# A change to a kernel

A Trainium2 kernel in Tile for eight cores. Each change is traced through the code before it is run; then its result is given, and at the end why.

## The reference

~~~python
import numpy as np
import jax
import jax.numpy as jnp
def _softmax(x, axis=-1):
    return jax.nn.softmax(x, axis=axis)
def _gelu(x):
    return jax.nn.gelu(x, approximate=True)
def _silu(x):
    return jax.nn.silu(x)
def _sigmoid(x):
    return jax.nn.sigmoid(x)
def _layernorm(x, axis=-1, eps=1e-05):
    m = jnp.mean(x, axis=axis, keepdims=True)
    v = jnp.var(x, axis=axis, keepdims=True)
    return (x - m) / jnp.sqrt(v + eps)
def _scatter_add(tgt, idx, src, axis=0):
    return tgt.at[idx].add(src)
def _segment_sum(src, seg, n):
    return jax.ops.segment_sum(src, seg, n)
kernel_name = 'mk_sandwich_d1_jaxref_r8_e9c993'
def setup_float32(seed: int=0):
    np.random.seed(seed)
    _w = jnp.asarray
    def _L0_attn_setup():
        import jax, jax.numpy as jnp
        import numpy as np
        B, T, C = (2, 256, 128)
        LAT = 32
        N_HEAD = 16
        HEAD_DIM = C // N_HEAD
        SCALE = 1.0 / np.sqrt(HEAD_DIM).astype(np.float32)
        key = jax.random.key(0)
        ks = jax.random.split(key, 9)
        s_in = 0.02
        return {'x': jax.random.normal(ks[0], (B, T, C), dtype=jnp.float32), 'wq_lat': jax.random.normal(ks[1], (C, LAT), dtype=jnp.float32) * s_in, 'wk_lat': jax.random.normal(ks[2], (C, LAT), dtype=jnp.float32) * s_in, 'wv_lat': jax.random.normal(ks[3], (C, LAT), dtype=jnp.float32) * s_in, 'wq_heads': jax.random.normal(ks[4], (LAT, C), dtype=jnp.float32) * s_in, 'wk_heads': jax.random.normal(ks[5], (LAT, C), dtype=jnp.float32) * s_in, 'wv_heads': jax.random.normal(ks[6], (LAT, C), dtype=jnp.float32) * s_in, 'w_proj': jax.random.normal(ks[7], (C, C), dtype=jnp.float32) * s_in, 'b_proj': jnp.zeros((C,), dtype=jnp.float32)}
    _L0_attn_in = _L0_attn_setup()
    def _L0_ffn_setup():
        import jax, jax.numpy as jnp
        import numpy as np
        D = 128
        E = 12
        HS = 2 * D
        HR = 3 * D
        TAU = 1.5
        def _geglu(h):
            a, g = jnp.split(h, 2, axis=-1)
            return a * jax.nn.gelu(g, approximate=False)
        key = jax.random.key(0)
        ks = jax.random.split(key, 12)
        def xavier(k, shape):
            fan_in, fan_out = (shape[-2], shape[-1])
            lim = jnp.sqrt(6.0 / (fan_in + fan_out))
            return jax.random.uniform(k, shape, jnp.float32, -lim, lim)
        x = jax.random.normal(ks[0], (2, 128, D), jnp.float32)
        Ws1 = xavier(ks[1], (D, 2 * HS))
        bs1 = jnp.zeros((2 * HS,), jnp.float32)
        Ws2 = xavier(ks[2], (HS, D))
        bs2 = jnp.zeros((D,), jnp.float32)
        We1 = xavier(ks[3], (E, D, 2 * HR))
        be1 = jnp.zeros((E, 2 * HR), jnp.float32)
        We2 = xavier(ks[4], (E, HR, D))
        be2 = jnp.zeros((E, D), jnp.float32)
        Wr = xavier(ks[5], (D, E))
        br = jnp.zeros((E,), jnp.float32)
        return {'x': x, 'Ws1': Ws1, 'bs1': bs1, 'Ws2': Ws2, 'bs2': bs2, 'We1': We1, 'be1': be1, 'We2': We2, 'be2': be2, 'Wr': Wr, 'br': br}
    _L0_ffn_in = _L0_ffn_setup()
    _d = {'L0_attn_x': _L0_attn_in['x'], 'L0_attn_wq_lat': _L0_attn_in['wq_lat'], 'L0_attn_wk_lat': _L0_attn_in['wk_lat'], 'L0_attn_wv_lat': _L0_attn_in['wv_lat'], 'L0_attn_wq_heads': _L0_attn_in['wq_heads'], 'L0_attn_wk_heads': _L0_attn_in['wk_heads'], 'L0_attn_wv_heads': _L0_attn_in['wv_heads'], 'L0_attn_w_proj': _L0_attn_in['w_proj'], 'L0_attn_b_proj': _L0_attn_in['b_proj'], 'L0_ffn_Ws1': _L0_ffn_in['Ws1'], 'L0_ffn_bs1': _L0_ffn_in['bs1'], 'L0_ffn_Ws2': _L0_ffn_in['Ws2'], 'L0_ffn_bs2': _L0_ffn_in['bs2'], 'L0_ffn_We1': _L0_ffn_in['We1'], 'L0_ffn_be1': _L0_ffn_in['be1'], 'L0_ffn_We2': _L0_ffn_in['We2'], 'L0_ffn_be2': _L0_ffn_in['be2'], 'L0_ffn_Wr': _L0_ffn_in['Wr'], 'L0_ffn_br': _L0_ffn_in['br']}
    _x0 = _d['L0_attn_x']
    _d['L0_attn_x'] = jax.random.normal(jax.random.fold_in(jax.random.key(0), 1), (16, 512, 128), dtype=_x0.dtype)
    del _x0
    return _d
def reference_float32(L0_attn_x, L0_attn_wq_lat, L0_attn_wk_lat, L0_attn_wv_lat, L0_attn_wq_heads, L0_attn_wk_heads, L0_attn_wv_heads, L0_attn_w_proj, L0_attn_b_proj, L0_ffn_Ws1, L0_ffn_bs1, L0_ffn_Ws2, L0_ffn_bs2, L0_ffn_We1, L0_ffn_be1, L0_ffn_We2, L0_ffn_be2, L0_ffn_Wr, L0_ffn_br):
    def _L0_attn_ref(x, wq_lat, wk_lat, wv_lat, wq_heads, wk_heads, wv_heads, w_proj, b_proj):
        import jax, jax.numpy as jnp
        import numpy as np
        B, T, C = (2, 256, 128)
        LAT = 32
        N_HEAD = 16
        HEAD_DIM = C // N_HEAD
        SCALE = 1.0 / np.sqrt(HEAD_DIM).astype(np.float32)
        Bx, Tx, Cx = x.shape
        q = x @ wq_lat @ wq_heads
        k = x @ wk_lat @ wk_heads
        v = x @ wv_lat @ wv_heads
        q = q.reshape(Bx, Tx, N_HEAD, HEAD_DIM).transpose(0, 2, 1, 3)
        k = k.reshape(Bx, Tx, N_HEAD, HEAD_DIM).transpose(0, 2, 1, 3)
        v = v.reshape(Bx, Tx, N_HEAD, HEAD_DIM).transpose(0, 2, 1, 3)
        att = jnp.einsum('bhqd,bhkd->bhqk', q, k) * SCALE
        causal = jnp.tril(jnp.ones((Tx, Tx), dtype=bool))
        att = jnp.where(causal[None, None], att, -jnp.inf)
        att = jax.nn.softmax(att, axis=-1)
        y = jnp.einsum('bhqk,bhkd->bhqd', att, v)
        y = y.transpose(0, 2, 1, 3).reshape(Bx, Tx, Cx)
        return y @ w_proj + b_proj
    def _L0_ffn_ref(x, Ws1, bs1, Ws2, bs2, We1, be1, We2, be2, Wr, br):
        import jax, jax.numpy as jnp
        import numpy as np
        D = 128
        E = 12
        HS = 2 * D
        HR = 3 * D
        TAU = 1.5
        def _geglu(h):
            a, g = jnp.split(h, 2, axis=-1)
            return a * jax.nn.gelu(g, approximate=False)
        B, T, Dm = x.shape
        xf = x.reshape(-1, Dm)
        ys = _geglu(xf @ Ws1 + bs1) @ Ws2 + bs2
        logits = (xf @ Wr + br) / TAU
        top_val, top_idx = jax.lax.top_k(logits, 2)
        top_w = jax.nn.softmax(top_val, axis=-1)
        onehot = jax.nn.one_hot(top_idx, E, dtype=x.dtype)
        w = jnp.einsum('nke,nk->ne', onehot, top_w)
        h = jnp.einsum('nd,edh->enh', xf, We1) + be1[:, None, :]
        act = _geglu(h)
        yE = jnp.einsum('enh,ehd->end', act, We2) + be2[:, None, :]
        yr = jnp.einsum('end,ne->nd', yE, w)
        return (ys + yr).reshape(B, T, Dm)
    x = L0_attn_x
    x = x + _layernorm(_L0_attn_ref(_layernorm(x, axis=-1), L0_attn_wq_lat, L0_attn_wk_lat, L0_attn_wv_lat, L0_attn_wq_heads, L0_attn_wk_heads, L0_attn_wv_heads, L0_attn_w_proj, L0_attn_b_proj), axis=-1)
    x = x + _layernorm(_L0_ffn_ref(_layernorm(x, axis=-1), L0_ffn_Ws1, L0_ffn_bs1, L0_ffn_Ws2, L0_ffn_bs2, L0_ffn_We1, L0_ffn_be1, L0_ffn_We2, L0_ffn_be2, L0_ffn_Wr, L0_ffn_br), axis=-1)
    return x
_drawn_inputs = setup_float32
def setup_float32(seed=0):
    import zlib
    import numpy as np
    out = dict(_drawn_inputs(seed))
    spreads = {'L0_attn_b_proj': (0.0, 0.1),
     'L0_ffn_bs1': (0.0, 0.1),
     'L0_ffn_bs2': (0.0, 0.1),
     'L0_ffn_be1': (0.0, 0.1),
     'L0_ffn_be2': (0.0, 0.1),
     'L0_ffn_br': (0.0, 0.1)}
    factors = {'L0_attn_wq_lat': 8.0,
     'L0_attn_wk_lat': 8.0,
     'L0_attn_wv_lat': 4.041,
     'L0_attn_wq_heads': 8.0,
     'L0_attn_wk_heads': 8.0,
     'L0_attn_wv_heads': 3.88,
     'L0_attn_w_proj': 3.796}
    for name, (base, spread) in spreads.items():
        noise = np.random.default_rng([zlib.crc32(name.encode()), seed]).standard_normal(out[name].shape)
        drawn = base * np.exp(spread * noise) if base else spread * noise
        out[name] = jnp.asarray(drawn.astype(out[name].dtype))
    for name, factor in factors.items():
        out[name] = (out[name] * factor).astype(out[name].dtype)
    return out
def setup_inputs():
    return {k: jnp.asarray(v).astype(jnp.bfloat16) for k, v in setup_float32(0).items()}
def reference(**inputs):
    out = reference_float32(**{k: v.astype(jnp.float32) for k, v in inputs.items()})
    return jax.tree.map(lambda v: v.astype(jnp.bfloat16), out)
~~~

## The kernel

This version passes the check below. Parts that the changes do not touch are left out, as marked.

~~~python
from concourse.libnrt import PhysicalAddress, get_dma_mask_from_physical, logical_to_physical_core_id
import math
import concourse.bass as bass
import concourse.tile as tile
from concourse import mybir
BF = mybir.dt.bfloat16
F16 = mybir.dt.float16
F32 = mybir.dt.float32
U32 = mybir.dt.uint32
I16 = mybir.dt.int16
ACTF = mybir.ActivationFunctionType
ALU = mybir.AluOpType
AX = mybir.AxisListType
LIM = 1e26
RD = 4
NS = 1024
WIN = [min(512, NS // (r + 1)) for r in range(12)]
CAP = [320, 216, 170, 160, 148, 128, 112, 96, 88, 80, 72, 64]
ES = 768 + 384
ET = mybir.EngineType
def input_shard_spec():
    return {"L0_attn_x": (("core_a", "core_b", "hbm"), None, None)}
def kernel(tc, ins, outs):
    nc = tc.nc
    out = outs[0]
    V, G, S, T = nc.vector, nc.gpsimd, nc.scalar, nc.tensor
    SC = 1.0 / (8.0 ** 0.5)
    EPS = 1e-5
    with tc.sbuf_pool(name="const", bufs=1) as cp, tc.sbuf_pool(name="work", bufs=2) as wp, \
            tc.sbuf_pool(name="pp", bufs=6) as ppool, \
            tc.psum_pool(name="ps_m", bufs=2) as ps_m:
        cm_s, cm_y = tc.psum_pool(name="ps_s", bufs=2), tc.psum_pool(name="ps_y", bufs=1)
        ps_s, ps_y = cm_s.__enter__(), cm_y.__enter__()
        S.preload_act_table_set("natural_log_exp_and_others")
        x = cp.tile([128, 8, 128], BF, name="x")
        lat = cp.tile([128, 96], BF, name="lat")
        hd, hdv = cp.tile([64, 128], BF, name="hd"), cp.tile([32, 128], BF, name="hdv")
        hds = [hd, hd, hdv]
        xin = lambda b: ins["L0_attn_x"][b, :, :].rearrange("(h p t) c -> p h (t c)", h=2, t=2)
        xh = lambda b: x[:, 4 * b:4 * b + 4, :].rearrange("p (h t) c -> p h (t c)", h=2)
        nc.sync.dma_start(out=xh(0)[:, 0], in_=xin(0)[:, 0])
        ld = lambda e, i, n: (e.dma_start(out=lat[:, 32 * i:32 * i + 32], in_=ins[f"L0_attn_w{n}_lat"][:, :]),
                              e.dma_start(out=hd[32 * i:32 * i + 32, :] if i < 2 else hdv[:], in_=ins[f"L0_attn_w{n}_heads"][:, :]))
        ld(nc.scalar, 0, "q")
        ld(nc.sync, 1, "k")
        nc.sync.dma_start(out=xh(0)[:, 1], in_=xin(0)[:, 1])
        ld(nc.sync, 2, "v")
        nc.sync.dma_start(out=xh(1), in_=xin(1))
        wraw2 = cp.tile([128, 128], BF, name="wraw2")
        nc.sync.dma_start(out=wraw2[:], in_=ins["L0_attn_w_proj"][:, :])
        braw = cp.tile([128, 128], BF, name="braw")
        nc.sync.dma_start(out=braw[:], in_=ins["L0_attn_b_proj"][:].rearrange("(o c) -> o c", o=1).broadcast_to([128, 128]))
        wall = cp.tile([128, 12, ES], BF, name="wall")
        wflat = wall[:].rearrange("p e h -> p (e h)")
        wbr = wp.tile([128, 8, 512], BF, name="Pw")[:].rearrange("p a b -> p (a b)")
        wraw, brow = wbr[:, 0:524], wbr[:, 524:1048]
        bra = wp.tile([128, 2, 4, NS], F16, name="Poh", bufs=1)[:].rearrange("p a b c -> p (a b c)").bitcast(BF)
        brs = [bra[:, 2304 * i:2304 * i + 2304] for i in range(3)] + [wp.tile([128, 8, 512], BF, name="Pw")[:].rearrange("p a b -> p (a b)")[:, 0:2304]]
        be = ins["L0_ffn_be1"][:, :].rearrange("(o e) h -> o e h", o=1)
        one = lambda a: a.rearrange("(o c) -> o c", o=1)
        nc.sync.dma_start(out=wraw[0:127, 0:512], in_=ins["L0_ffn_Ws1"][0:127, :])
        nc.sync.dma_start(out=wraw[0:127, 512:524], in_=ins["L0_ffn_Wr"][0:127, :])
        nc.sync.dma_start(out=wraw[127:128, 0:512], in_=one(ins["L0_ffn_bs1"][:]))
        nc.sync.dma_start(out=wraw[127:128, 512:524], in_=one(ins["L0_ffn_br"][:]))
        nc.sync.dma_start(out=wall[127:128, :, 0:768], in_=be)
        ws2 = cp.tile([128, 2, 128], BF, name="ws2")
        nc.sync.dma_start(out=ws2[:], in_=ins["L0_ffn_Ws2"][:, :].rearrange("(k p) d -> p k d", p=128))
        b2 = cp.tile([128, 128], BF, name="b2")
        gT = [cp.tile([128, 512], BF, name=f"gT{b}") for b in range(2)]
        for e in range(0, 12, 3):
            nc.sync.dma_start(out=wall[0:127, e:e + 3, 0:768],
                              in_=ins["L0_ffn_We1"][e:e + 3, 0:127, :].rearrange("e p h -> p e h"))
        identb = cp.tile([128, 128], BF, name="identb")
        ident = cp.tile([128, 128], F16, name="ident")
        ones = cp.tile([128, 128], BF, name="ones")
        tri = cp.tile([128, 128], BF, name="tri")
        mq = cp.tile([128, 8], F32, name="mq")
        epsc = cp.tile([128, 1], F32, name="epsc")
        sums = cp.tile([128, 44], F32, name="sums")
        nhalf = cp.tile([128, 8], F32, name="nhalf")
        onesj = cp.tile([128, 4, 32], BF, name="onesj")
        wpe = cp.tile([128, 128], BF, name="wpe")
        u32 = lambda ap: ap.bitcast(U32)
        vp, xg = [], []
        for b in range(2):
            vp.append(cp.tile([128, 4, 4, 160], BF, name=f"vp{b}"))
            xg.append(cp.tile([128, NS + 512], F16, name=f"xg{b}"))
        man = tc.manual_schedule(engines={ET.PE, ET.Activation, ET.DVE})
        man.__enter__()
        V.memset(onesj[:], 0.0)
        V.memset(wpe[:], 0.0)
        G.memset(ones[:], 1.0)
        G.affine_select(out=identb[:], in_=ones[:], pattern=[[1, 128]], compare_op=ALU.is_equal, fill=0.0, base=0, channel_multiplier=-1)
        V.memset(epsc[:], EPS)
        V.memset(nhalf[:], -0.5)
        for j in range(4):
            V.memset(onesj[:, j, 8 * j:8 * j + 8], 1.0)
        V.memset(vp[0][:], 0.0)
        V.tensor_copy(out=ident[:], in_=identb[:])
        V.tensor_reduce(out=mq[:], in_=identb[:].rearrange("p (i j d) -> p j i d", i=2, j=8), axis=AX.XY, op=ALU.add)
        def warm(n):
            pm = ps_m.tile([128, 2, 128], F32, name="pm", tag="m")
            for _ in range(n):
                T.matmul(pm[:], lhsT=wpe[:], rhs=wpe[:].unsqueeze(1).broadcast_to([128, 2, 128]), start=True, stop=True)
        iota12 = cp.tile([128, 12], F32, name="iota12")
        iota_s = cp.tile([128, NS], F16, name="iota_s")
        info0 = cp.tile([128, 4], F32, name="info0")
        islot = cp.tile([128, 8], F32, name="islot")
        eoff = cp.tile([128, 12], F32, name="eoff")
        every = cp.tile([128, 2, 8, 512], BF, name="every")
        def late_consts():
            for t_ in brs:
                G.memset(u32(t_[96:128]), 0)
            G.memset(u32(b2[:]), 0)
            nc.sync.dma_start(out=b2[0:12, :], in_=ins["L0_ffn_be2"][:, :])
            nc.sync.dma_start(out=b2[12:13, :], in_=one(ins["L0_ffn_bs2"][:]))
            G.memset(u32(brow[96:128]), 0)
            G.affine_select(out=tri[:], in_=ones[:], pattern=[[1, 128]], compare_op=ALU.is_gt, fill=0.0, base=0, channel_multiplier=-1)
            G.iota(iota12[:], pattern=[[1, 12]], base=0, channel_multiplier=0, allow_small_or_imprecise_dtypes=True)
            G.iota(iota_s[:], pattern=[[1, NS]], base=0, channel_multiplier=0, allow_small_or_imprecise_dtypes=True)
            G.iota(islot[:], pattern=[[128, 8]], base=0, channel_multiplier=1, allow_small_or_imprecise_dtypes=True)
            G.iota(info0[:], pattern=[[128, 4]], base=0, channel_multiplier=1, allow_small_or_imprecise_dtypes=True)
            G.iota(eoff[:], pattern=[[ES, 12]], base=0, channel_multiplier=0, allow_small_or_imprecise_dtypes=True)
            brow_load()
            G.memset(nslots[:], float(NS))
            G.memset(ebase[:], math.exp(1 / 1.5))
            G.memset(mone[:], -1.0)
            for r in range(12):
                G.memset(caps[:, r:r + 1], float(CAP[r]))
            for b in range(2):
                G.memset(u32(gT[b][:]), 0)
                G.memset(u32(xg[b][:, NS:]), 0)
            for i, t_ in enumerate(brs):
                nc.sync.dma_start(out=t_[0:127].rearrange("p (e h) -> p e h", e=3), in_=ins["L0_ffn_We1"][3 * i:3 * i + 3, 127:128, :].rearrange("e p h -> p e h").broadcast_to([127, 3, 768]))
            for k in range(3):
                nc.sync.dma_start(out=wall[:, :, 768 + 128 * k:896 + 128 * k], in_=ins["L0_ffn_We2"][:, 128 * k:128 * k + 128, :].rearrange("e p d -> p e d"))
        def brow_load():
            nc.sync.dma_start(out=brow[0:127, 0:512], in_=ins["L0_ffn_Ws1"][127:128, :].broadcast_to([127, 512]))
            nc.sync.dma_start(out=brow[0:127, 512:524], in_=ins["L0_ffn_Wr"][127:128, :].broadcast_to([127, 12]))
        ws1 = cp.tile([128, 524], F16, name="ws1")
        wall16 = wflat.bitcast(F16).rearrange("p (e h) -> p e h", e=12)
        def fold_weights():
            V.tensor_tensor(out=ws1[:], in0=wraw, in1=brow, op=ALU.subtract)
            yield
            for i in range(12):
                V.tensor_tensor(out=wall16[:, i, 0:768], in0=wall[:, i, 0:768], in1=brs[i // 3].rearrange("p (e h) -> p e h", e=3)[:, i % 3], op=ALU.subtract)
                yield
        def drain(g):
            for _ in g:
                pass
        def ln_stats(src, n, tag, act=False):
            st = wp.tile([128, n, 6], F32, name="st", tag="st" + tag)
            mv = wp.tile([128, n, 2], F32, name="mv", tag="mv" + tag)
            rs = wp.tile([128, n], F32, name="rs", tag="rs" + tag)
            for t in range(n):
                V.bn_stats(out=st[:, t, :], in_=src(t))
            for t in range(n):
                V.bn_aggr(out=mv[:, t, :], in_=st[:, t, :])
            if act:
                S.activation(out=rs[:], in_=mv[:, :, 1], func=ACTF.Ln, bias=epsc[:])
                S.activation(out=rs[:], in_=rs[:], func=ACTF.Exp, scale=-0.5)
            else:
                V.tensor_scalar(out=rs[:], in0=mv[:, :, 1], scalar1=EPS, scalar2=None, op0=ALU.add)
                G.tensor_tensor(out=rs[:], in0=rs[:], in1=nhalf[:, 0:n], op=ALU.pow)
            return mv, rs
        def normalized(src, mv, rs, xn, t0, n):
            for t in range(n):
                V.tensor_scalar(out=xn[:, t0 + t, :], in0=src(t), scalar1=mv[:, t, 0:1], scalar2=rs[:, t:t + 1], op0=ALU.subtract, op1=ALU.mult)
        mine = cp.tile([128, 8, 128], BF, name="mine")
        x1 = cp.tile([128, 8, 128], F32, name="x1")
        wqkv = cp.tile([128, 384], F16, name="wqkv")
        def qkv_weights(i0, i1):
            rows = slice(32 * i0, 32 * i1)
            n = 32 * (i1 - i0)
            pt = ps_m.tile([96, 128], BF, name="pm", tag="m")
            T.transpose(pt[0:n], lat[:, rows], identb[:])
            latT = wp.tile([64, 128], BF, name="latT")
            V.tensor_copy(out=latT[0:n], in_=pt[0:n])
            yield
            pw = ps_s.tile([128, 2, 512], F32, name="s_ps") if i0 == 0 else ps_m.tile([128, 1, 512], F32, name="pm", tag="m")
            for i in range(i1 - i0):
                T.matmul(pw[:, i, 0:128], lhsT=latT[32 * i:32 * i + 32, :], rhs=hds[i0 + i][32 * i:32 * i + 32, :], start=True, stop=True, tile_position=(32 * i, 0))
            (S.copy if i0 == 0 else V.tensor_copy)(out=wqkv[:, 128 * i0:128 * i1].rearrange("p (a c) -> p a c", c=128), in_=pw[:, 0:i1 - i0, 0:128])
        def qkv(b, h, st):
            src = lambda t: x[:, 4 * b + 2 * h + t, :]
            first = b + h == 0
            mv, rs = ln_stats(src, 2, "a", act=first)
            yield
            xn = wp.tile([128, 2, 128], F16, name="xna")
            normalized(src, mv, rs, xn, 0, 2)
            yield
            pT = ps_m.tile([128, 2, 128], F16, name="pm", tag="m")
            for t in range(2):
                T.transpose(pT[:, t, :], xn[:, t, :], ident[:])
            xT = wp.tile([128, 256], F16, name="xTa")
            V.tensor_copy(out=xT[:].rearrange("c (p t) -> c p t", t=2), in_=pT[:].rearrange("c t p -> c p t"))
            yield
            if h == 0:
                st["qm"] = wp.tile([128, 8, 512], F16, name="qm")
                st["kT"] = wp.tile([128, 512], F16, name="kT")
            qs = slice(256 * h, 256 * h + 256)
            qm, kT = st["qm"], st["kT"]
            pk = ps_m.tile([128, 512], F32, name="pm", tag="m")
            T.matmul(pk[:, 0:256], lhsT=wqkv[:, 128:256], rhs=xT[:], start=True, stop=True)
            pq = ps_m.tile([128, 512], F32, name="pm", tag="m") if first else pk
            q0 = 0 if first else 256
            T.matmul(pq[:, q0:q0 + 256], lhsT=wqkv[:, 0:128], rhs=xT[:], start=True, stop=True)
            qT = wp.tile([128, 512], F16, name="qT", tag="qT", bufs=3)
            V.tensor_copy(out=kT[:, qs], in_=pk[:, 0:256])
            (S.copy if first else V.tensor_copy)(out=qT[:, 0:256], in_=pq[:, q0:q0 + 256])
            for j in (0, 1, 4, 5, 2, 3, 6, 7):
                V.tensor_scalar(out=qm[:, j, qs], in0=qT[:, 0:256], scalar1=mq[:, j:j + 1], scalar2=None, op0=ALU.mult)
            yield
            pv = ps_m.tile([128, 2, 128], F32, name="pm", tag="m")
            for t in range(2):
                T.matmul(pv[:, t, :], lhsT=xT[:, 128 * t:128 * t + 128], rhs=wqkv[:, 256:384], start=True, stop=True)
            V.tensor_copy(out=vp[b][:, 2 * h:2 * h + 2, :, :].rearrange("p t i (j e) -> p (t i) j e", e=40)[:, :, :, 0:8],
                          in_=pv[:].rearrange("p t (i j d) -> p (t i) j d", i=4, j=4))
        GROUPS = [[(j, 0, 256 * (j % 2), 0, 256) for j in jj] for jj in ((0, 1), (2, 3))]
        GROUPS += [[(j, 1, 128 * j, 128, 128) for j in range(4)]]
        GROUPS += [[(j, kb, 256 * kb, 256, 256) for kb in (0, 1)] for j in range(4)]
        GROUPS += [[(j, 2, 256 * (j % 2), 256, 256) for j in jj] for jj in ((0, 1), (2, 3))]
        GROUPS += [[(j, 3, 128 * j, 384, 128) for j in range(4)]]
        NG, NA = len(GROUPS), 3
        def s_mm(b, st, u):
            segs, sp = GROUPS[u // 2], u % 2
            s_ps = ps_s.tile([128, 2, 512], F32, name="s_ps")
            for (j, kb, co, q0, n) in segs:
                for s in range(2):
                    hs = slice(64 * s, 64 * s + 64)
                    T.matmul(s_ps[:, s, co:co + n], lhsT=st["kT"][hs, 128 * kb:128 * kb + 128],
                             rhs=st["qm"][hs, 4 * sp + j, q0:q0 + n], start=True, stop="MT" not in st, tile_position=(64 * s, 0))
                    if "MT" in st:
                        c = 2 * (4 * sp + j) + s
                        T.matmul(s_ps[:, s, co:co + n], lhsT=identb[:, c:c + 1].broadcast_to([128, 128]), rhs=st["MT"][:, q0:q0 + n], start=False, stop=True)
            st["s", u] = s_ps
        def softexp(b, st, u):
            segs = GROUPS[u // 2]
            P = ppool.tile([128, 2, 512], BF, name="P")
# ... lines 240 to 251 left out
        def pv_mm(b, st, gi, den):
            h = int(gi >= NA)
            if gi in (0, NA) and not den:
                st["YD", h] = ps_y.tile([128, 2, 256], F32, name="YD", tag=f"YD{h}")
# ... lines 256 to 259 left out
            for si, (j, kb, co, q0, n) in enumerate(GROUPS[gi]):
                for i in range(4):
                    lh = onesj[:, j, :] if den else vp[b][:, kb, i, 32 * j:32 * j + 32]
                    T.matmul(dst[32 * i:32 * i + 32, den, q0 - 256 * h:q0 - 256 * h + n], lhsT=lh, rhs=Ps[i % 2][:, i // 2, co:co + n],
                             start=(first and si == 0), stop=(last and si == len(GROUPS[gi]) - 1), tile_position=(0, 32 * i), skip_group_check=True)
        def normalize(b, st, h):
            yd = st["YD", h]
            lnd = wp.tile([128, 256], F32, name="lnd", tag="gel", bufs=3)
            rec = wp.tile([128, 256], F32, name="rec", tag="qT", bufs=3)
            S.activation(out=lnd[:], in_=yd[:, 1, :], func=ACTF.Ln)
            S.activation(out=rec[:], in_=lnd[:], func=ACTF.Exp, scale=-1.0, accum_out=None if "MT" in st else sums[:, 40 + 2 * b + h:41 + 2 * b + h])
            yT = wp.tile([128, 256], F16, name="yT")
            V.tensor_tensor(out=yT[:], in0=yd[:, 0, :], in1=rec[:], op=ALU.mult)
            st["yT", h] = yT
        ebase, mone = cp.tile([128, 4], F32, name="ebase"), cp.tile([128, 4], F32, name="mone")
        okd = cp.tile([128, 44], BF, name="okd")
        okc = cp.tile([1, 68], F32, name="okc")
        caps = cp.tile([1, 12], F32, name="caps")
        nslots = cp.tile([1, 2, 13], F32, name="nslots")
        def check_counts(b, regs):
            n = nslots[:, b]
            G.tensor_copy(out=n[:, 0:12], in_=regs[0:1, 1, :])
            d = wp.tile([1, 12], F32, name="dcount")
            G.tensor_tensor(out=d[:], in0=n[:, 1:13], in1=n[:, 0:12], op=ALU.subtract)
            G.tensor_tensor(out=d[:], in0=d[:], in1=caps[:], op=ALU.subtract)
            G.tensor_scalar(out=okc[:, 44 + 12 * b:56 + 12 * b], in0=d[:], scalar1=0.0, scalar2=128.0, op0=ALU.is_le, op1=ALU.mult)
        def unsafe():
            V.tensor_scalar(out=okd[:], in0=sums[:], scalar1=LIM, scalar2=None, op0=ALU.is_le)
            pz = ps_m.tile([1, 44], F32, name="pm", tag="m")
            T.matmul(pz[:], lhsT=ones[:, 0:1], rhs=okd[:], start=True, stop=True)
            V.tensor_copy(out=okc[:, 0:44], in_=pz[:])
            z = wp.tile([1, 2], F32, name="z")
            V.tensor_reduce(out=z[:, 0:1], in_=okc[:], axis=AX.X, op=ALU.min)
            fl = wp.tile([1, 2], I16, name="fl")
            V.tensor_scalar(out=fl[:, 0:1], in0=z[:, 0:1], scalar1=127.5, scalar2=None, op0=ALU.is_lt)
            return fl
        def everywhere(fl):
            _, v_ = nc.values_load_multi_w_load_instructions(fl[0:1, 0:1], engines=[ET.PE, ET.Activation, ET.DVE, ET.Pool, ET.SP], min_val=0, max_val=1,
                                                             skip_runtime_bounds_check_because="a comparison")
            return v_[0]
        def row_max(b, st):
            st["MT"] = wp.tile([128, 512], BF, name="MT", tag="qT", bufs=3)
            for qb in range(4):
                M = wp.tile([128, 128], BF, name="M", tag="Rv", bufs=1)
                V.memset(M[:], 0.0)
                for u in range(8):
                    s_ps = ps_s.tile([128, 2, 512], F32, name="s_ps")
# ... lines 307 to 309 left out
                    sc = wp.tile([128, 8, 512], BF, name="Pw")[:, 0:4, :].rearrange("p a b -> p (a b)").bitcast(F32).rearrange("p (s k) -> p s k", s=2)
# ... lines 311 to 313 left out
                pt = ps_m.tile([128, 128], BF, name="pm", tag="m")
                T.transpose(pt[:], M[:], identb[:])
                V.tensor_scalar(out=st["MT"][:, 128 * qb:128 * qb + 128], in0=pt[:], scalar1=-1.0, scalar2=None, op0=ALU.mult)
        wproj, bproj = cp.tile([128, 128], F16, name="wproj"), cp.tile([128, 128], F16, name="bproj")
        def center_proj():
            for raw, dst in ((wraw2, wproj), (braw, bproj)):
                m = wp.tile([128, 1], F32, name="cmean", bufs=2)
                V.tensor_reduce(out=m[:], in_=raw[:], axis=AX.X, op=ALU.add)
                V.tensor_scalar(out=m[:], in0=m[:], scalar1=1.0 / 128, scalar2=None, op0=ALU.mult)
                V.tensor_scalar(out=dst[:], in0=raw[:], scalar1=m[:], scalar2=None, op0=ALU.subtract)
        def post(b, st, h):
            yT = st["yT", h]
            pa = ps_m.tile([128, 2, 128], F32, name="pm", tag="m")
# ... lines 327 to 329 left out
            if h == 0:
                st["xn2"] = wp.tile([128, 4, 128], F16, name="xn2")
                st["xT2"] = wp.tile([128, 512], F16, name="xT2")
                st["mx"] = wp.tile([128, 4, 8], F32, name="mx")
                st["ix"] = wp.tile([128, 4, 8], U32, name="ix")
                st["sel2"] = wp.tile([128, 2, 4, 12], F32, name="sel2")
                st["sel"] = wp.tile([128, 4, 12], BF, name="sel")
# ... lines 337 to 348 left out
            pT = ps_m.tile([128, 2, 128], F16, name="pm", tag="m")
# ... lines 350 to 353 left out
            pl = ps_m.tile([128, 2, 12], F32, name="pm", tag="m")
# ... lines 355 to 357 left out
            lg = wp.tile([128, 2, 12], F32, name="lg")
# ... lines 359 to 364 left out
            ixf = wp.tile([128, 2, 2], F32, name="ixf")
# ... lines 366 to 369 left out
        def route(b, st):
            mx, sel2, sel = st["mx"], st["sel2"], st["sel"]
            pc = ps_m.tile([128, 5, 12], F32, name="pm", tag="m")
# ... lines 373 to 375 left out
            cnt = wp.tile([128, 5, 12], F32, name="cnt")
            V.tensor_copy(out=cnt[:], in_=pc[:])
            key = wp.tile([128, 12], F32, name="key")
            V.scalar_tensor_tensor(out=key[:], in0=cnt[:, 4, :], scalar=16.0, in1=iota12[:], op0=ALU.mult, op1=ALU.subtract)
            q12 = [128, 12, 12]
            cm = wp.tile([128, 2, 12, 12], F32, name="cm")
# ... lines 382 to 384 left out
            ro = wp.tile([128, 2, 12], F32, name="ro")
            V.tensor_reduce(out=ro[:], in_=cm[:], axis=AX.X, op=ALU.add)
            posE = wp.tile([128, 4, 12], F32, name="posE")
            V.tensor_tensor(out=posE[:], in0=cnt[:, 0:4, :], in1=ro[:, 1, :].unsqueeze(1).broadcast_to([128, 4, 12]), op=ALU.add)
            pp_ = wp.tile([128, 2, 4, 12], F32, name="pp_")
            V.tensor_tensor(out=pp_[:], in0=sel2[:], in1=posE[:].unsqueeze(1).broadcast_to([128, 2, 4, 12]), op=ALU.mult)
            pos = wp.tile([128, 2, 4], F32, name="pos")
            V.tensor_reduce(out=pos[:], in_=pp_[:], axis=AX.X, op=ALU.add)
            md = wp.tile([128, 3, 4], F32, name="md")
# ... lines 394 to 398 left out
            R = wp.tile([128, 12, 12], F32, name="R")
            V.tensor_tensor(out=R[:], in0=iota12[:].unsqueeze(2).broadcast_to(q12), in1=ro[:, 0, :].unsqueeze(1).broadcast_to(q12), op=ALU.is_equal)
            Rv = wp.tile([128, 2, 12, 12], F32, name="Rv", bufs=1)
            for k in range(2):
                V.tensor_tensor(out=Rv[:, k], in0=R[:], in1=(ro[:, 1, :] if k else eoff[:]).unsqueeze(1).broadcast_to(q12), op=ALU.mult)
            regs = wp.tile([128, 2, 12], F32, name="regs")
            V.tensor_reduce(out=regs[:], in_=Rv[:], axis=AX.X, op=ALU.add)
            ri = wp.tile([128, 2, 16], I16, name="ri")
# ... lines 407 to 410 left out
        def gates(st):
            mx, sel2 = st["mx"], st["sel2"]
            w2 = wp.tile([128, 2, 4], F32, name="w2")
            e_ = wp.tile([128, 4], F32, name="dlt")
# ... lines 415 to 419 left out
            gt2 = wp.tile([128, 2, 4, 12], F32, name="gt2")
            G.tensor_tensor(out=gt2[:], in0=sel2[:], in1=w2[:].unsqueeze(3).broadcast_to([128, 2, 4, 12]), op=ALU.mult)
            gate = wp.tile([128, 4, 13], BF, name="gate")
            G.memset(gate[:, :, 12:13], 1.0)
            G.tensor_tensor(out=gate[:, :, 0:12], in0=gt2[:, 0], in1=gt2[:, 1], op=ALU.add)
            st["w2"], st["gate"] = w2, gate
        def onehots(st, h, on_act=()):
            if h == 0:
                st["PD"] = wp.tile([128, 2, 4, NS], F16, name="Poh", bufs=1)
            hs = slice(512 * h, 512 * h + 512)
            md = st["md"]
            for t0 in (0, 2):
                for t in (t0, t0 + 1):
                    if t in on_act:
                        S.activation(out=st["PD"][:, 1, t, hs], in_=iota_s[:, hs], func=ACTF.Abs, scale=2.0, bias=md[:, 0, t:t + 1])
                for t in (t0 + 1, t0):
                    P, Q = st["PD"][:, 0, t, hs], st["PD"][:, 1, t, hs]
                    if t in on_act:
                        V.tensor_scalar(out=P, in0=Q, scalar1=md[:, 2, t:t + 1], scalar2=None, op0=ALU.is_equal)
                        st["Ps", t] = (0,)
                    else:
                        for k in range(2):
                            V.tensor_scalar(out=st["PD"][:, k, t, hs], in0=iota_s[:, hs], scalar1=st["pos"][:, k, t:t + 1], scalar2=None, op0=ALU.is_equal)
                        st["Ps", t] = (0, 1)
                yield
        def dispatch(b, st):
            xn2 = st["xn2"]
            for h in range(2):
                px = ps_m.tile([128, 512], F32, name="pm", tag="m")
                for t in range(4):
                    for k in st["Ps", t]:
                        T.matmul(px[:], lhsT=xn2[:, t, :], rhs=st["PD"][:, k, t, 512 * h:512 * h + 512], start=(t + k == 0), stop=(t == 3 and k == st["Ps", t][-1]))
                    if t == 1:
                        yield
                S.copy(out=xg[b][:, 512 * h:512 * h + 512], in_=px[:])
                yield
        def slot_info(st):
            info = wp.tile([128, 4, 4], F16, name="info")
            w2 = st["w2"]
            G.tensor_copy(out=info[:, :, 0], in_=info0[:])
            G.tensor_copy(out=info[:, :, 1], in_=w2[:, 1, :])
            G.tensor_tensor(out=info[:, :, 2], in0=w2[:, 0, :], in1=w2[:, 1, :], op=ALU.subtract)
            G.tensor_copy(out=info[:, :, 3], in_=st["pos"][:, 0, :])
            yield
            pi = ps_m.tile([128, 8, 4], F32, name="pm", tag="m")
            for blk in range(8):
                for t in range(4):
                    for k in st["Ps", t]:
                        T.matmul(pi[:, blk, :], lhsT=st["PD"][:, k, t, 128 * blk:128 * blk + 128], rhs=info[:, t, :], start=(t + k == 0), stop=(t == 3 and k == st["Ps", t][-1]))
                if blk == 3:
                    yield
            yield
            si = wp.tile([128, 8, 4], F32, name="sinfo")
            V.tensor_copy(out=si[:], in_=pi[:])
            V.tensor_tensor(out=si[:, :, 3], in0=si[:, :, 3], in1=islot[:], op=ALU.is_equal)
            V.tensor_tensor(out=si[:, :, 2], in0=si[:, :, 2], in1=si[:, :, 3], op=ALU.mult)
            V.tensor_tensor(out=si[:, :, 1], in0=si[:, :, 1], in1=si[:, :, 2], op=ALU.add)
            st["si"] = si
        def scatter(st, npool):
            st["Pw"] = wp.tile([128, 8, 512], BF, name="Pw")
            for blk in range(8):
                for e_, c in ([(V, slice(0, 512))] if blk >= npool else [(G, slice(0, 256)), (G, slice(256, 512))]):
                    e_.tensor_scalar(out=st["Pw"][:, blk, c], in0=iota_s[:, c], scalar1=st["si"][:, blk, 0:1], scalar2=st["si"][:, blk, 1:2], op0=ALU.is_equal, op1=ALU.mult)
                if blk % 2:
                    yield
        def fetch(b, ri):
            ws = {}
            _, wd = nc.values_load_multi_w_load_instructions(ri[0:1, 0, RD:12], engines=[ET.SP], min_val=0, max_val=11 * ES, skip_runtime_bounds_check_because="argsort of 12 expert counts")
            for r in range(RD, 12):
                ws[r] = wp.tile([128, ES], BF, name=f"wsort{r}", bufs=1)
                nc.sync.dma_start(out=ws[r][:], in_=wflat[:, bass.ds(wd[r - RD], ES)])
            return ws
        def registers(st, rd):
            ri = st["ri"]
            why = "argsort of 12 expert counts; starts are sums of counts"
            _, st["wo"] = nc.values_load_multi_w_load_instructions(ri[0:1, 0, 0:rd], engines=[ET.PE], min_val=0, max_val=11 * ES, skip_runtime_bounds_check_because=why)
            _, st["so"] = nc.values_load_multi_w_load_instructions(ri[0:1, 1, 0:12], engines=[ET.PE], min_val=0, max_val=NS, skip_runtime_bounds_check_because=why)
            _, st["sv"] = nc.values_load_multi_w_load_instructions(ri[0:1, 1, 0:12], engines=[ET.Activation], min_val=0, max_val=NS, skip_runtime_bounds_check_because=why)
        def stream(b, st, ranks, cap, via_act):
            w16 = wflat.bitcast(F16)
            todo, downs, depth = [], [], 2 if via_act else 1
            def product():
                dst, c0, n, W, ha, gel, r, last = todo.pop(0)
                V.tensor_tensor(out=dst[:, c0:c0 + n, 0:W], in0=ha[:, 0:n * W].rearrange("p (c w) -> p c w", c=n),
                                in1=gel[:, 0:n * W].rearrange("p (c w) -> p c w", c=n), op=ALU.mult)
                return [(r, dst)] if last and r >= 0 else []
            def down(r, act):
                W = cap[r]
                w2_ = (lambda c: wflat[:, bass.ds(st["wo"][r] + 768 + 128 * c, 128)]) if r < len(st["wo"]) else (lambda c: st["ws"][r][:, 768 + 128 * c:896 + 128 * c])
                py = ps_f.tile([128, 512], F32, name="y", tag="y", bufs=2)
                for c in range(3):
                    T.matmul(py[:, 0:W], lhsT=w2_(c), rhs=act[:, c, 0:W], start=(c == 0), stop=(c == 2))
                S.copy(out=st["yg"][:, bass.ds(st["sv"][r], W)], in_=py[:, 0:W])
                st["down"] = r
            for r in ranks:
                if r < 0:
                    W, nch, rhs = 512, 2, st["xT2"][:]
                    w1 = lambda c: ws1[:, 128 * c:128 * c + 128]
                    st["acts"] = dst = wp.tile([128, 2, 512], BF, name="acts")
                else:
                    if r == 0:
                        st["yg"] = wp.tile([128, NS + 512], BF, name="yg")
                    W, nch, rhs = cap[r], 3, xg[b][:, bass.ds(st["so"][r], cap[r])]
                    if r < len(st["wo"]):
                        w1 = lambda c: w16[:, bass.ds(st["wo"][r] + 128 * c, 128)]
                    else:
                        w1 = lambda c: st["ws"][r][:].bitcast(F16)[:, 128 * c:128 * c + 128]
                    dst = wp.tile([128, 3, 512], BF, name="act", bufs=3)
                per = max(1, min(nch, 512 // W))
                for c0 in range(0, nch, per):
                    n = min(per, nch - c0)
                    hg = ps_f.tile([128, 512], F32, name="h", tag="h", bufs=2 if "MT" in st else 4)
                    if 2 * n * W > 512:
                        ha = ps_f.tile([128, 512], F32, name="h", tag="h", bufs=2 if "MT" in st else 4)
                    else:
                        ha = hg[:, n * W:2 * n * W]
                    for o, h_ in ((nch, hg), (0, ha)):
                        for c in range(n):
                            T.matmul(h_[:, W * c:W * c + W], lhsT=w1(o + c0 + c), rhs=rhs, start=True, stop=True)
                    gel = wp.tile([128, 512], BF, name="gel", bufs=3)
                    S.activation(out=gel[:, 0:n * W], in_=hg[:, 0:n * W], func=ACTF.Gelu)
                    if st.get("warm"):
                        warm(st["warm"])
                    if via_act:
                        hb = wp.tile([128, 512], BF, name="hb", tag="qT", bufs=3)
                        S.copy(out=hb[:, 0:n * W], in_=ha[:, 0:n * W])
                        ha = hb
                    for d in downs:
                        down(*d)
                    downs = product() if len(todo) == depth else []
                    todo.append((dst, c0, n, W, ha, gel, r, c0 + n == nch))
                    yield
            while downs or todo:
                for d in downs:
                    down(*d)
                downs = product() if todo else []
                yield
        def combine(b, st, cut):
            gate, Pw = st["gate"], st["Pw"]
            pg = ps_m.tile([13, 512], BF, name="pm", tag="m")
            for t in range(4):
                T.transpose(pg[:, 128 * t:128 * t + 128], gate[:, t, :], identb[:])
            V.tensor_copy(out=gT[b][0:13, :], in_=pg[:])
            yield
            po = st["po"] = ps_m.tile([128, 4, 128], F32, name="pm", tag="m")
            for t in range(4):
                ts = slice(128 * t, 128 * t + 128)
                T.matmul(po[:, t, :], lhsT=gT[b][:, ts], rhs=b2[:], start=(t == 0), stop=False, skip_group_check=True)
                for c in range(2):
                    T.matmul(po[:, t, :], lhsT=st["acts"][:, c, ts], rhs=ws2[:, c, :], start=False, stop=False, skip_group_check=True)
            yield
            ys = wp.tile([128, 8, 128], BF, name="ys")
            def turned(b0, b1):
                pt_ = ps_m.tile([128, 8, 128], BF, name="pm", tag="m")
                for blk in range(b0, b1):
                    T.transpose(pt_[:, blk, :], st["yg"][:, 128 * blk:128 * blk + 128], identb[:])
                S.copy(out=ys[:, b0:b1, :], in_=pt_[:, b0:b1, :])
            def summed(ts, b0, b1):
                for t in ts:
                    for blk in range(b0, b1):
                        T.matmul(po[:, t, :], lhsT=Pw[:, blk, 128 * t:128 * t + 128], rhs=ys[:, blk, :], start=False, stop=(t == 3 and blk == 7), skip_group_check=True)
            turned(0, cut)
            yield
            if cut < 8:
                summed((0, 1), 0, cut)
                yield
                turned(cut, 8)
                summed((2, 3), 0, cut)
                summed(range(4), cut, 8)
            else:
                for t in range(4):
                    summed((t,), 0, 8)
                    if t < 3:
                        yield
            yield
        def finish_(b, st):
            po = st["po"]
            mv, rs = ln_stats(lambda t: po[:, t, :], 4, "d")
            yield
            nm = wp.tile([128, 4], F32, name="nm")
            V.scalar_tensor_tensor(out=nm[:], in0=mv[:, :, 0], scalar=-1.0, in1=rs[:], op0=ALU.mult, op1=ALU.mult)
            res = wp.tile([128, 4, 128], F32, name="fin", bufs=1)
            x1b = x1[:, 4 * b:4 * b + 4, :]
            for t in range(4):
                if t < 2:
                    V.tensor_scalar(out=res[:, t, :], in0=po[:, t, :], scalar1=rs[:, t:t + 1], scalar2=nm[:, t:t + 1], op0=ALU.mult, op1=ALU.add)
                else:
                    S.activation(out=res[:, t, :], in_=po[:, t, :], func=ACTF.Identity, scale=rs[:, t:t + 1], bias=nm[:, t:t + 1])
            for t in (0, 2):
                G.tensor_tensor(out=mine[:, 4 * b + t:4 * b + t + 2, :], in0=res[:, t:t + 2, :], in1=x1b[:, t:t + 2, :], op=ALU.add)
        def finish_last(b, po):
            res = wp.tile([128, 4, 128], F32, name="fin", bufs=1)
            x1b = x1[:, 4 * b:4 * b + 4, :]
            mvs = []
            for t0, tag in ((0, "b"), (2, "c")):
                st = wp.tile([128, 2, 6], F32, name="st", tag="st" + tag)
                mv = wp.tile([128, 2, 2], F32, name="mv", tag="mv" + tag)
                for t in range(2):
                    V.bn_stats(out=st[:, t, :], in_=po[:, t0 + t, :])
                for t in range(2):
                    V.bn_aggr(out=mv[:, t, :], in_=st[:, t, :])
                mvs.append(mv)
            for t0, tag, mv in ((0, "b", mvs[0]), (2, "c", mvs[1])):
                rs = wp.tile([128, 2], F32, name="rs", tag="rs" + tag)
                S.activation(out=rs[:], in_=mv[:, :, 1], func=ACTF.Ln, bias=epsc[:])
                S.activation(out=rs[:], in_=rs[:], func=ACTF.Exp, scale=-0.5)
                nm = wp.tile([128, 4], F32, name="nm")[:, 0:2]
# ... lines 627 to 642 left out
        def pv(i):
            if 0 <= i < 4 * NG:
                b, k = divmod(i, 2 * NG)
                pv_mm(b, (st0, st1)[b], k // 2, k % 2)
        def attn(b, st, s0, nxt=None):
            def ahead(u):
                if u < 2 * NG:
                    s_mm(b, st, u)
                elif nxt is not None:
                    s_mm(1 - b, nxt, u - 2 * NG)
# ... lines 653 to 661 left out
        def onehots0():
            for h in range(2):
                yield from onehots(st0, h)
        gens["h"] = onehots0()
        w = lambda: warm(1)
        nz = lambda b, h: lambda: (normalize(b, (st0, st1)[b], h), warm(1))
        zv = lambda i: lambda: G.memset(u32(vp[1][:, i].rearrange("p b c -> p (b c)")), 0)
        hooks = {0: ["wv", "B0", late_consts, lambda: warm(4)], 1: ["wv", "B0", lambda: warm(2)], 2: ["A0", "B0", w], 3: [w, zv(0)], 4: ["A1", w, zv(1)], 5: [center_proj, w, zv(2)], 6: ["B0", "A1"], 7: [w, zv(3)],
                 8: ["A1"], 9: ["A1", nz(0, 0)], 10: ["f", w], 11: ["pA0", "A1"], 12: ["B1", w], 13: ["pA0", "f", w], 14: ["B1", w], 15: ["pA0", "f", w], 16: ["B1"], 17: ["pA0", "f"], 18: ["B1"], 19: ["pA0", "f"],
# ... lines 671 to 686 left out
        with tc.psum_pool(name="ps_f", bufs=1, reuse_waits="tile") as ps_f:
            drain(gens["f"])
            gens["e0"] = stream(0, st0, [-1] + list(range(12)), CAP, True)
            gens["e1"] = stream(1, st1, [-1] + list(range(12)), CAP, False)
            gens["i0"], gens["i1"] = slot_info(st0), slot_info(st1)
            gens["s0"], gens["s1"] = scatter(st0, 6), scatter(st1, 2)
# ... lines 693 to 781 left out
~~~

## The check

Each version is built for the chip and then run in the instruction-level simulator with its race detector on. The run must end, and the outputs must be finite and agree with the reference within bounds. A version can fail by a data race, a semaphore race, a deadlock, NaN or inf, wrong values, a read of memory that it has not written, or a refusal by the build. The simulator fills memory that was never written with NaN and refuses most reads of bytes that still belong to an earlier tile. Tile gives a tile its slot at its first write; tiles of one tag take their slots in the order in which the code first writes them, while other ready work may be reordered; a deadlock over slots is found when the kernel is built. The race detector takes semaphore waits and drains, with what follows from them, as order. Queue order serves between TensorE's matmuls and transposes, except in the row-tile case below; on another engine it does not order a compute instruction's write after an earlier compute instruction's read, whatever the distance. It also counts as data races, when nothing orders them, two engines on one PSUM bank and 32-partition quadrant, reads included; two matmuls from different row tiles of one tiling mode into one bank and quadrant; and two Pool instructions in which different Q7 cores both read or both write the same 16 partitions, the cores being counted from each operand's start partition. A wait on an engine's compute instruction covers its earlier compute instructions. Most reads of SBUF or PSUM bytes last written under another tensor's name are refused, padding included.

## Change 1, to the kernel above

~~~diff
--- before.py
+++ after.py
@@ -15,7 +15,7 @@
 RD = 4
 NS = 1024
 WIN = [min(512, NS // (r + 1)) for r in range(12)]
-CAP = [320, 216, 170, 160, 148, 128, 112, 96, 88, 80, 72, 64]
+CAP = [192, 192, 170, 160, 148, 128, 112, 96, 88, 80, 72, 64]
 ES = 768 + 384
 ET = mybir.EngineType
 def input_shard_spec():
@@ -81,10 +81,11 @@
         onesj = cp.tile([128, 4, 32], BF, name="onesj")
         wpe = cp.tile([128, 128], BF, name="wpe")
         u32 = lambda ap: ap.bitcast(U32)
-        vp, xg = [], []
+        vp, xg, ygs = [], [], []
         for b in range(2):
             vp.append(cp.tile([128, 4, 4, 160], BF, name=f"vp{b}"))
             xg.append(cp.tile([128, NS + 512], F16, name=f"xg{b}"))
+            ygs.append(cp.tile([128, NS + 512], BF, name=f"yg{b}"))
         man = tc.manual_schedule(engines={ET.PE, ET.Activation, ET.DVE})
         man.__enter__()
         V.memset(onesj[:], 0.0)
@@ -130,6 +131,7 @@
             for b in range(2):
                 G.memset(u32(gT[b][:]), 0)
                 G.memset(u32(xg[b][:, NS:]), 0)
+                G.memset(u32(ygs[b][:]), 0)
             for i, t_ in enumerate(brs):
                 nc.sync.dma_start(out=t_[0:127].rearrange("p (e h) -> p e h", e=3), in_=ins["L0_ffn_We1"][3 * i:3 * i + 3, 127:128, :].rearrange("e p h -> p e h").broadcast_to([127, 3, 768]))
             for k in range(3):
@@ -518,7 +520,7 @@
                     st["acts"] = dst = wp.tile([128, 2, 512], BF, name="acts")
                 else:
                     if r == 0:
-                        st["yg"] = wp.tile([128, NS + 512], BF, name="yg")
+                        st["yg"] = ygs[b]
                     W, nch, rhs = cap[r], 3, xg[b][:, bass.ds(st["so"][r], cap[r])]
                     if r < len(st["wo"]):
                         w1 = lambda c: w16[:, bass.ds(st["wo"][r] + 128 * c, 128)]
~~~

### Trace

1. Hunks in order.
   - `CAP`: ranks 0 and 1 go from 320 and 216 to 192 each. This touches the `caps` memsets in `late_consts` and `cap[r]` in `stream` for both batches: `xg` windows, `h` and `y` PSUM widths, `act` columns, `yg` windows.
   - The list `ygs` is declared, and two tiles `yg0`, `yg1` `[128, NS + 512]` BF enter pool `const`.
   - `G.memset(u32(ygs[b][:]), 0)` is added on Pool.
   - `st["yg"] = ygs[b]` replaces a `work` tile of tag `yg`.

2. Windows at the new width. For rank 0, W = 192, nch = 3 and `per = min(3, 512 // 192)` = 2.
   - Trip c0 = 0: n = 2 and 2·2·192 = 768 > 512, so `hg` and `ha` are separate tiles using 384 columns each, inside one bank.
   - Trip c0 = 2: n = 1 and 384 ≤ 512, so `ha = hg[:, 192:384]`.
   - Rank 1 at 216 had the same split (864, then 432). Rank 0 at 320 had per = 1 and three two-bank trips; it now has two trips.
   - Every chunk of `dst` is written: 0, 1, then 2, with `c0 + n == nch` on the last. `down` reads `act[:, c, 0:192]` for c = 0..2, all written by `product`.

3. Shared bank at rank 0, c0 = 2. Does a second `start=True` spoil the first product? The Trainium skill's PSUM page says `first_mm` clears bits, not data, over the bank. Each matmul here is a whole group (`start=True, stop=True`) on its own columns, so nothing accumulates later. The gelu on ACT and the product on DVE read one bank; Tile serializes two engines on a bank of one tensor. Closed.

4. PSUM slots. Four `h` slots serve the fast path. With depth 1, the `ha` of trip i is freed by `product()` emitted in trip i+1 after that trip's matmuls. At most 2 + 2 slots are live in one stream; trip i+2 reuses what gelu i and product i freed. With `via_act`, `S.copy` frees `ha` in its own trip. Trips at ranks 0 and 1 now need 2, 1, 2, 1 slots where they needed 2, 2, 2, 2, 1. How the lines left out interleave `e0` and `e1` cannot be seen; demand per trip does not rise. Each generator has one yield fewer; the printed lines do not show a fixed count of steps.

5. Does a count over 192 lose tokens? `nslots` differences are the rank counts, `caps` holds the same `CAP`, and `is_le ... mult 128` puts 0 into `okc` on an excess. `unsafe` takes the minimum and compares it to 127.5, so the flag becomes 1. The narrower window is therefore guarded by the same constant. The branch that uses the flag is in lines left out; `WIN` is `min(512, NS // (r + 1))`, an upper bound on the r-th largest count, which suits a recomputation.

6. Gap bytes. Take a rank 0 count of 210: rank 0 writes columns 0..191 and rank 1 starts at 210, so 192..209 get no `S.copy`. `turned` reads `st["yg"][:, 128 * blk:128 * blk + 128]`, columns 0..1023. With the former fresh tile those 18 columns would be unwritten. Now the Pool memset fills all 1536 columns, under the same tensor name, before any `S.copy`. The speculative result stays finite, and the flag reports it.

7. The memset itself. 1536 BF elements are 3072 bytes, viewed as 768 U32 words, a whole number. It is an SBUF destination, legal on Pool. All cores write their own 16 partitions. Its neighbours on Pool write `xg` tails and `gT`, disjoint tiles. The ACT `S.copy` into `yg` is a later overlapping write from another engine; Tile tracks WAW and supplies the semaphore. `late_consts` is in hook 0, ahead of `stream`.

8. Reuse of `yg`. The removed tile brought a slot-release wait on repeated use of tag `yg`. If a second pass runs, it writes the same persistent tile after `turned` of the first pass read it; Tile tracks that WAR directly, as it must for `xg`, also persistent. The two batches have distinct tiles, so `e1` does not overwrite what `combine(0)` reads.

9. Space. Tag `yg` held 2 · 3072 = 6144 bytes in `work`; `const` gains 2 · 3072 = 6144. Net growth is nil. The end of the widest window is `so + W` ≤ 1024 + 192, within 1536; with `WIN` it is at most 1536.

10. Weighing. No printed line shows a certain fault. The riskiest new access is the read of `yg` columns in a gap, closed by `G.memset(u32(ygs[b][:]), 0)`. The remaining risk is that the smaller caps send the run into the recomputation, whose driver is not printed; wrong values or a stall there would be the alternatives. The forecast is a pass.

Verdict before the run: it passes the check (chance of passing: 73 in 100).

### Result

The version passed the check.

## Why change 1 passed

A near version produced NaN or inf:

~~~text
concourse.bass_interp.WorkerFailure: Worker process crashed during simulation: 1 (exit code 1), 8 (exit code 1)
Worker 1 raised bass_rust.NonfiniteError: pm_2190 has 4352 nan elements, 3.3203125%
(The other workers' errors are in this exception's `raised`, and on stderr.)
~~~

From that version to this one:

~~~diff
--- before.py
+++ after.py
@@ -82,8 +82,9 @@
         wpe = cp.tile([128, 128], BF, name="wpe")
         u32 = lambda ap: ap.bitcast(U32)
-        vp, xg = [], []
+        vp, xg, ygs = [], [], []
         for b in range(2):
             vp.append(cp.tile([128, 4, 4, 160], BF, name=f"vp{b}"))
             xg.append(cp.tile([128, NS + 512], F16, name=f"xg{b}"))
+            ygs.append(cp.tile([128, NS + 512], BF, name=f"yg{b}"))
         man = tc.manual_schedule(engines={ET.PE, ET.Activation, ET.DVE})
         man.__enter__()
@@ -131,4 +132,5 @@
                 G.memset(u32(gT[b][:]), 0)
                 G.memset(u32(xg[b][:, NS:]), 0)
+                G.memset(u32(ygs[b][:]), 0)
             for i, t_ in enumerate(brs):
                 nc.sync.dma_start(out=t_[0:127].rearrange("p (e h) -> p e h", e=3), in_=ins["L0_ffn_We1"][3 * i:3 * i + 3, 127:128, :].rearrange("e p h -> p e h").broadcast_to([127, 3, 768]))
@@ -519,5 +521,5 @@
                 else:
                     if r == 0:
-                        st["yg"] = wp.tile([128, NS + 512], BF, name="yg")
+                        st["yg"] = ygs[b]
                     W, nch, rhs = cap[r], 3, xg[b][:, bass.ds(st["so"][r], cap[r])]
                     if r < len(st["wo"]):
~~~

The fragile place is the read in `turned`: it transposes all 1024 columns of `yg`, while each `S.copy` in `down` writes only `W = cap[r]` of them. With `CAP` at 192, a rank 0 or rank 1 count above 192 leaves columns that no window reaches.

The near version took a fresh `wp.tile` for `yg`, so those columns were never written. Its message fits: 4352 elements at 3.3203125% gives a tile of 131072, the size of `pt_` (`[128, 8, 128]`, tag `m`, named `pm`) and of no other printed `pm` tile. A transpose puts one slot on a partition with 128 features, so 4352 / 128 = 34 slots lay in gaps on worker 1. The simulator fills unwritten memory with NaN, by the stated check.

`G.memset(u32(ygs[b][:]), 0)` writes all 1536 columns of the persistent tile that `stream` now uses, so the gap holds zeros. The speculative values there are still wrong, but `caps` holds the same `CAP`: the excess puts 0 in `okc`, and `unsafe` raises its flag. The calls of `check_counts` and `unsafe` and the branch on that flag are left out; likely that branch recomputes with wider windows, and the pass agrees with that.

On a chip. No chip run of this version is shown, and a pass in the simulator leaves that open.

The trace in hindsight. The forecast was right. Step 6 decided it: a count over 192 leaves columns no `S.copy` writes, and the memset fills them under the same tensor name; its 210 was an example, and the near run gives 34 gap slots on worker 1. Step 5 added the guard that makes finite garbage harmless. 

The result settles step 10's doubt about the recomputation for these inputs: worker 1 does exceed a cap, and the outputs still agree. That step and step 5 leaned on the unprinted branch; step 4 left the interleaving of `e0` and `e1` open, and the build found no slot deadlock.

To carry over. When a write window is narrowed below the possible count and a flag catches the excess, check that every byte the speculative path still reads has been written, since the flag does not keep a NaN from turning up on the way.
